# A change to a kernel

A Trainium2 kernel in raw Bass. Each change is traced through the code before it is run; then its result is given, and at the end why.

## The inputs

The reference program's inputs, by name, type and shape:

~~~text
x: float32 [16, 128, 256]
ctx_1024: float32 [16, 128, 256]
g_xattn: float32 [1]
g_ffn: float32 [1]
L0_xattn_ln_g: float32 [256]
L0_xattn_ln_b: float32 [256]
L0_xattn_cln_g: float32 [256]
L0_xattn_cln_b: float32 [256]
L0_xattn_Wq: float32 [256, 1024]
L0_xattn_Wkv: float32 [256, 128]
L0_xattn_Wo: float32 [1024, 256]
L0_xattn_Wff1: float32 [256, 2048]
L0_xattn_Wff2: float32 [1024, 256]
L0_ffn_gate_w: float32 [8, 256]
L0_ffn_up_w: float32 [8, 256, 256]
L0_ffn_up_b: float32 [8, 256]
L0_ffn_down_w: float32 [8, 256, 256]
L0_ffn_down_b: float32 [8, 256]
L0_ffn_sh_up_w: float32 [256, 256]
L0_ffn_sh_up_b: float32 [256]
L0_ffn_sh_down_w: float32 [256, 256]
L0_ffn_sh_down_b: float32 [256]
~~~

## The kernel

This version passes the check below. Parts that the changes do not touch are left out, as marked.

~~~python
from contextlib import ExitStack
import numpy as np
import concourse.bass as bass
from concourse import mybir
F32 = mybir.dt.float32
F32R = mybir.dt.float32r
I32 = mybir.dt.int32
ALU = mybir.AluOpType
ACT = mybir.ActivationFunctionType
AX = mybir.AxisListType
P = 128
NB, D = 16, 256
H, DH = 16, 64
FF = 1024
NE, HID = 8, 256
KT = D // P
NG = NB // 2
GT = 2 * P
NU = 8
NFF = FF // P
EPS = 1e-5
NEWTON = 3
LN_STEPS = 9 + 3 * NEWTON
RSQRT_GUESS = 0x5F3759DF
WO_T = H * DH // P
NEXT = ["K", "V", "QP0", "QP1"]
MIX_PRO = ["TXc", "TXx"] + NEXT
MIX_MID = ["FF0", "QP2", "FF1", "FF2", "QP3", "FF3", "FF4", "X1T", "FF5", "GL", "TXc", "FF6", "FF7",
           "TXx"] + NEXT
MIX_FIRST = [n for n in MIX_MID if n not in ("X1T", "GL")]
MIX_LAST = [n for n in MIX_MID if n not in ["TXc", "TXx"] + NEXT] + ["RK"]
def mix_index(name, g, first, last):
    if g is None:
        return MIX_PRO.index(name)
    if first:
        return len(MIX_PRO) + MIX_FIRST.index(name)
    base = len(MIX_PRO) + len(MIX_FIRST) - len(MIX_MID)
    return g * len(MIX_MID) + (base + (MIX_LAST if last else MIX_MID).index(name))
def ln_base(call):
    return call * LN_STEPS
def mix_bank(name, g, first, last):
    if g is None or first:
        return mix_index(name, g, first, last) % 3
    return (len(MIX_PRO) + len(MIX_FIRST) + (MIX_LAST if last else MIX_MID).index(name)) % 3
CHUNKS_A = ["wkv", "wq0", "wq1", "ff1_0", "ff2_0", "wo_0", "ff1_1", "ff1_2", "ff2_1", "wo_1", "ff1_3"]
EARLY = 6
CHUNK_SLOT = {0: [6], 1: [7], 2: [8], 3: [9], 4: [10]}
LO_ON_POOL = (2, 4, 5, 6, 7, 8, 9, 10)
NSTAGE = 4
NCA = len(CHUNKS_A)
NPOS = NE + 1
STEPS = 4
ST = 4 * P
TPS = ST // P
TILES = 2 * NB + NE - 1
WINDOW = 4
NWIN = (TILES + 1) // WINDOW
SHIFT = 3
assert (TILES - 3) % WINDOW == 0
NTOK = NB * P
REGION = NTOK + P
PAD_ROW = NE * REGION
NPAD = NE - 1
IDLE_ROW = PAD_ROW + NPAD * P
ROW = D + 2 * NE
AHEAD = 2 * GT + P
NTAB = 44
ROUTE_STEPS = 10
USE_X1T, USE_GL = 0, 1
USE_DOWN = [2, 4, 6, 8]
NUSE = 10
RING = 8
def program(nc, x, ctx_in, g_xattn, g_ffn, ln_g, ln_b, cln_g, cln_b, Wq, Wkv, Wo, Wff1, Wff2,
            gate_w, up_w, up_b, down_w, down_b, sh_up_w, sh_up_b, sh_down_w, sh_down_b, out):
    stack = ExitStack()
    with stack:
        def sb(name, shape, dt=F32):
            return stack.enter_context(nc.sbuf_tensor(name, shape, dt))
        def sem(name):
            return stack.enter_context(nc.semaphore(name))
# ... lines 81 to 92 left out
        ones, before = gate_t[:, 4 * NE:4 * NE + P], gate_t[:, 4 * NE + P:4 * NE + 2 * P]
# ... lines 94 to 97 left out
        NROW = 4 + NE + 1 + NE
# ... lines 99 to 103 left out
        norm_probs = sb("norm_probs", [P, 2, 1024])
# ... lines 105 to 137 left out
        def route(width, dt=F32):
            at = next(place_at)
            for _ in range(width // 2 - 1):
                next(place_at)
            t = routing[:, at:at + width]
            return t if dt == F32 else t.bitcast(dt)
# ... lines 144 to 160 left out
        def pairs(rows, k):
            return rows[:, :, D:ROW].rearrange("p t (e k) -> p t e k", k=2)[:, :, :, k:k + 1].rearrange(
                "p t e k -> p t (e k)")
# ... lines 164 to 193 left out
        slot_rows = nc.dram_tensor("slot_rows", (IDLE_ROW + 4 * P, ROW), F32).ap()
        bias_rows = nc.dram_tensor("bias_rows", (2, 2 * NE + 1, D), F32).ap()
        out_rows = out.rearrange("b p d -> (b p) d")
        bank = [stack.enter_context(nc.psum_tensor(f"bank{i}", [P, 512], F32)) for i in range(8)]
# ... lines 198 to 208 left out
        ring_hi_done = sem("ring_hi_done")
        ring_ready = sem("ring_ready")
# ... lines 211 to 279 left out
        y_copied = sem("y_copied")
# ... lines 281 to 289 left out
        def buffer(n):
            if n < NCA:
                i = n % NSTAGE
                return (stage[:, i, :] if i < 2 else spare[:, 0:1024] if i == 2 else slow_stage), i
            i = (0, 1, 3, 0, 1, 3, 2, 0, 1)[n - NCA]
            return (stage[:, i, :] if i < 2 else pr.rearrange("p s h n -> p (s h n)") if i == 2
                    else slow_stage), i
        def tile_loop(eng, step):
            for t in range(-2, WINDOW + 2):
                step(t, t % 4, None)
            with eng.Fori(1, (TILES - 3) // WINDOW - 1) as i:
                for j in range(WINDOW):
                    step(i * WINDOW + (2 + j), (2 + j) % 4, (i, j))
            for t in range(TILES - 1 - WINDOW, TILES + 2):
                step(t, t % 4, None)
        def runs(t):
            return not isinstance(t, int) or 0 <= t < TILES
        def chunk_split(n):
            c, (src, _) = CHUNKS_A[n], buffer(n)
            i = int(c[-1])
            if c.startswith("wq"):
                return src, wq[0][:, i, :], wq[1][:, i, :]
            if c.startswith("ff1"):
                w = [t.rearrange("p k (h n) -> p (k h) n", h=2)[:, :, 256 * i:256 * i + 256] for t in wf1]
                return src.rearrange("p (k n) -> p k n", k=4), w[0], w[1]
            w = [t[:, 4 * i:4 * i + 4, :] for t in (wf2 if c.startswith("ff2") else wo)]
            return src.rearrange("p (k n) -> p k n", k=4), w[0], w[1]
        def expert_split(c):
            dst = shared if c == 0 else experts[:, (c - 1) * 2048:c * 2048].rearrange("p (m k n) -> p m k n", m=4, k=KT)
            return buffer(NCA + c)[0].rearrange("p (m k n) -> p m k n", m=2, k=KT), dst
        def chunk_loads(n):
            s, _ = buffer(n)
            if n >= NCA:
                c = n - NCA
                s = s.rearrange("p (m k n) -> p m k n", m=2, k=KT)
                pair = (sh_up_w, sh_down_w) if c == 0 else (up_w[c - 1], down_w[c - 1])
# ... lines 326 to 332 left out
            if name.startswith("ff1"):
                src = Wff1.rearrange("(k p) (h n) -> p k h n", p=P, h=2)[:, :, :, 256 * i:256 * i + 256]
                dst = s.rearrange("p (k h n) -> p k h n", k=KT, h=2)
                return [(dst[:, k], src[:, k]) for k in range(KT)]
            w = Wff2 if name.startswith("ff2") else Wo
            return [(s.rearrange("p (k n) -> p k n", k=4), w.rearrange("(k p) n -> p k n", p=P)[:, 4 * i:4 * i + 4, :])]
        def stage_value(n):
            return 16 * sum(len(chunk_loads(m)) for m in range(n + 1) if buffer(m)[1] == buffer(n)[1])
        def landed(eng, n):
            eng.wait_ge(stage_full[buffer(n)[1]], stage_value(n))
        def split(eng, n):
            eng.wait_ge(chunk_split_done[n] if n < NCA else ring_ready, 1 if n < NCA else n - NCA + 1)
        def halves(bank_ap, two):
            return bank_ap[:, :].rearrange("p (a n) -> p a n", a=two)
        @block.sync
        def _(sp):
            def load_x(g):
                sp.dma_start(xs[:, 2 * g:2 * g + 2, :], x[2 * g:2 * g + 2].rearrange("b p d -> p b d")
                             ).then_inc(x_in[g], 16)
            def load_ctx(g):
                if g > 0:
                    sp.wait_ge(cnorm_done, g)
                sp.dma_start(ct[:, :, :], ctx_in[2 * g:2 * g + 2].rearrange("b p d -> p b d")
                             ).then_inc(ctx_loaded, 16)
            def load_chunk(n):
                buf = buffer(n)[1]
                before = [m for m in range(n) if buffer(m)[1] == buf]
                if before:
                    split(sp, before[-1])
                for dst, src in chunk_loads(n):
                    sp.dma_start(dst, src).then_inc(stage_full[buf], 16)
            load_ctx(0)
            load_x(0)
            for n in range(NCA):
                load_chunk(n)
                if n == EARLY - 1:
# ... lines 369 to 378 left out
            for c in range(3):
                load_chunk(NCA + c)
            for g in range(3, NG):
                load_ctx(g)
# ... lines 383 to 397 left out
            for c in range(3, 6):
                load_chunk(NCA + c)
            sp.wait_ge(pT_filled, NG * NU)
            load_chunk(NCA + 6)
            load_chunk(NCA + 7)
            sp.wait_ge(wo_done, NG * NU)
            for a in range(2):
                sp.dma_start(brow[a:a + 1, :].bitcast(F32),
                             bias_rows[a, 0:2 * NE].rearrange("(o r) d -> o (r d)", o=1)).then_inc(brow_in, 16)
            load_chunk(NCA + 8)
            def store_tiles(j):
                sp.wait_ge(dn_freed, USE_DOWN[j] + 2)
                sp.dma_start(out[2 + TPS * j:2 + TPS * j + TPS].rearrange("b p d -> p b d"), xs[:, TPS * j:TPS * j + TPS, :]
                             ).then_inc(written, 16)
            def load_tile(t, slot_of):
                packed = sp.value_load(tile_row[0:1, bass.ds(t, 1)], min_val=0, max_val=(IDLE_ROW // P) * 16 - 1)
                unit = sp.snap(packed >> 4)
                sp.dma_start(rows_g[:, slot_of, :], by_tile[bass.ds(unit, 1), :, 0:D].rearrange("a p n -> p (a n)")
                             ).then_inc(gathered[slot_of], 16)
                sp.dma_start(meta[:, bass.ds(t, 1), :].rearrange("p a n -> p (a n)"),
                             pairs_by_tile[bass.ds(unit, 1), :, bass.ds(packed & (NE - 1), 1), :].rearrange("a p e k -> p (a e k)")
                             ).then_inc(gathered[slot_of], 16)
# ... lines 420 to 437 left out
        def _(pool):
# ... lines 439 to 442 left out
            pool.dma_start(dbrow[0:1, :], sh_down_b.rearrange("(a n) -> a n", a=1)).then_inc(dbrow_in, 16)
            pool.dma_start(dbrow[1:NPOS, :], down_b).then_inc(dbrow_in, 16)
            pool.memset(ones.bitcast(F32), 1.0)
            pool.memset(chosen.bitcast(F32), 0.0)
# ... lines 447 to 456 left out
            def split_lo(n):
                src, hi, lo = chunk_split(n)
                pool.wait_ge(chunk_hi_done, n)
                pool.tensor_tensor(lo, src, hi.bitcast(F32), ALU.subtract).then_inc(chunk_split_done[n], 1)
            def transposed_lo(dst, count, ready):
                pool.wait_ge(tfh_done, count)
                pool.tensor_tensor(dst[1][:, :, :], tf[:, :, :], dst[0][:, :, :].bitcast(F32), ALU.subtract
                                   ).then_inc(ready, 1)
            def expert_lo(c):
                src, dst = expert_split(c)
                pool.wait_ge(ring_hi_done, c + 1)
                for m in range(2):
                    done = pool.tensor_tensor(dst[:, 2 * m + 1], src[:, m], dst[:, 2 * m].bitcast(F32), ALU.subtract)
                done.then_inc(ring_ready, 1)
            def send(rows, k):
                pool.indirect_dma_start(slot_rows[:, :], bass.IndirectOffsetOnAxis(ap=slot[:, k:k + 1], axis=0),
                                        rows[:, k // 2, :], None).then_inc(routed, 16)
            def iteration(g, first=False, last=False):
                for s in range(NU):
# ... lines 476 to 481 left out
                    pool.tensor_tensor(uT[1][:, s % 2, :], uf[:, :], uT[0][:, s % 2, :].bitcast(F32),
                                       ALU.subtract).then_inc(u_ready, 1)
                    if s == 0 and not first:
                        pool.wait_ge(slots_done, g)
# ... lines 486 to 513 left out
                    if s == 6 and last:
                        expert_lo(0)
                    if s == 7 and last:
                        expert_lo(1)
                    if first:
                        for n in CHUNK_SLOT.get(s, []):
                            split_lo(n)
                if not last:
                    transposed_lo(xnT, g * 2 + 4, xnT_ready)
                if first:
                    pool.memset(xrow[:, :, D:ROW], 0.0).then_inc(token_done, 1)
                    pool.wait_ge(token_done, 1)
                    pool.iota(tokens, [[P, 2], [0, NE]], base=0, channel_multiplier=1).then_inc(token_done, 1)
            split_lo(2)
            split_lo(4)
            split_lo(5)
            iteration(0, first=True)
            with pool.Fori(1, NG - 1) as g:
                iteration(g)
            iteration(NG - 1, last=True)
            expert_lo(2)
            expert_lo(3)
            pool.wait_ge(pads_stored, 16 * (NE + 1 + NPAD))
            pool.wait_ge(slots_done, NG)
            pool.wait_ge(row_copied, NG)
            pool.wait_ge(token_done, NG + 1)
            for k in range(4):
                send(xrow, k)
            for i in range(4):
                r = slice(32 * i, 32 * i + 32)
                pool.dma_start(out[0, r, :], pad_row[r, 0:D]).then_inc(y_added[i], 16)
            pool.wait_ge(slots_done, NG + 1)
            for k in range(4):
                send(xrow_last, k)
            pool.wait_ge(written, 16 * TPS)
            for t in range(TILES):
                pool.wait_ge(y_copied, t + 1)
                if t >= 1:
                    due = pool.value_load(turn[0:1, t:t + 1], min_val=0, max_val=16)
                if t >= 3:
                    pool.wait_ge(y_added[(t - 3) % 4], 16 * ((t - 3) // 4) + 32)
                if t >= 2:
                    pool.wait_ge(y_added[(t - 2) % 4], due + (16 * ((t - 2) // 4) + 16))
                if t >= 1:
                    pool.wait_ge(y_added[(t - 1) % 4], due + (16 * ((t - 1) // 4) + 16))
                else:
                    for i in range(4):
                        pool.wait_ge(y_added[i], 16)
                pool.sem_inc(send_steps, 1)
                at = (t % RING) * D
                pool.indirect_dma_start(out_rows, bass.IndirectOffsetOnAxis(ap=meta[:, t, 0:1].bitcast(I32), axis=0),
                                        ys[:, at:at + D], None, compute_op=ALU.add).then_inc(y_added[t % 4], 16)
            for i in range(4):
                pool.wait_ge(y_added[i], 16 * len(range(i, TILES, 4)) + 16)
        @block.scalar
        def _(act):
            for i, v in enumerate((ln_g, ln_b, cln_g, cln_b, sh_up_b)):
                act.dma_start(rows[i:i + 1, :], v.rearrange("(a n) -> a n", a=1)).then_inc(rows_in, 16)
            act.dma_start(rows[5:5 + NE, :], up_b).then_inc(rows_in, 16)
            act.dma_start(rows[5 + NE:NROW, :], gate_w).then_inc(rows_in, 16)
            for i, v in enumerate((g_xattn, g_ffn)):
                act.dma_start(gates_in[:, i:i + 1], v.rearrange("(a n) -> a n", a=1).broadcast_to((P, 1))
                              ).then_inc(gates_loaded, 16)
            def transposed_hi(name, g, first, last, dst):
                act.wait_ge(mix_freed, mix_index(name, g, first, last) + 1)
                act.activation(dst[:, :, :], tf[:, :, :], ACT.Copy).then_inc(tfh_done, 1)
            def keys_values_hi(g, first, last):
                b = mix_ps[mix_bank("K", g, first, last)]
# ... lines 582 to 592 left out
            def queries_hi(pair, g, first, last):
                b = mix_ps[mix_bank(f"QP{pair}", g, first, last)]
                act.wait_ge(mix_filled, mix_index(f"QP{pair}", g, first, last) + 1)
                act.activation(q[0][:, 2 * pair:2 * pair + 2, :], halves(b, 2), ACT.Copy).then_inc(qh_done, 1)
            def attended_hi(u, very_first):
                act.wait_ge(pv_filled, u + 1)
                if not very_first:
                    act.wait_ge(wo_done, u)
                v = pv_ps[:, :].rearrange("p (m a n) -> p m a n", m=2, a=2)
                for a in range(2):
                    r = slice(DH * a, DH * a + DH)
                    done = act.activation(oT[0][r, :, :], v[r, :, a, :], ACT.Copy)
                done.then_inc(oh_done, 1)
            def probs_hi(u, very_first):
                act.wait_ge(pT_filled, u + 1)
                if not very_first:
                    act.wait_ge(pv_filled, u)
                act.activation(pT[0][:, :], t_ps[:, :], ACT.Copy).then_inc(pTh_done, 1)
# ... lines 611 to 664 left out
            def x1_hi(g, b):
                act.activation(xmT[0][:, :, bass.ds(g * GT, GT)], halves(b, KT), ACT.Copy).then_inc(xmh_done, 1)
            def second_exp(g):
                act.wait_ge(gap_done, g + 1)
                act.activation(second, gap, ACT.Exp).then_inc(gexp_done, 1)
            def expert_hi(c):
                src, dst = expert_split(c)
                landed(act, NCA + c)
                act.activation(dst[:, 0::2], src, ACT.Copy).then_inc(ring_hi_done, 1)
            def split_hi(n):
                src, hi, _ = chunk_split(n)
                landed(act, n)
                act.activation(hi, src, ACT.Copy).then_inc(chunk_hi_done, 1)
            split_hi(1)
            split_hi(2)
# ... lines 680 to 694 left out
            def hidden_hi(step):
                for m in range(KT):
                    act.wait_ge(up_filled, step * KT + m + 1)
                    if step > 0:
                        act.wait_ge(h_ready, step * KT + m - KT + 1)
                    act.activation(hf[:, m, :], up_ps[2 * (step % 2) + m][:, :], ACT.Silu, bias=cols[:, m, 4:5]
                                   ).then_inc(silu_done, 1)
                    act.wait_ge(silu_done, step * KT + m + 1)
                    if m == 0 and step >= 2:
                        act.wait_ge(dn_filled, USE_DOWN[step - 2] + 2)
                    act.activation(hh[:, step % 2, 0, m, :], hf[:, m, :], ACT.Copy).then_inc(hh_done, 1)
# ... lines 706 to 722 left out
            def tile_step(t, c, loop):
                if runs(t):
                    act.wait_ge(tile_up_filled, t + 1)
                    if not (isinstance(t, int) and t < 2):
                        act.wait_ge(hT_filled, t - 1)
                    act.activation(hs[:, c % 2, :], bank[2 + c % 2][:, 0:HID], ACT.Silu).then_inc(tile_silu_done, 1)
                if runs(t + 2):
                    act.wait_ge(gT_filled, t + 3)
                    act.activation(xg[0][:, c % 2], halves(bank[c % 2], 4)[:, 0:2, :], ACT.Copy).then_inc(xgh_done, 1)
                if runs(t - 1):
                    act.wait_ge(hT_filled, t)
                    if not (isinstance(t, int) and t < 3):
                        act.wait_ge(tile_down_filled, t - 2)
                    act.activation(hsT[0][(c + 1) % 2][:, :, :], halves(bank[4 + (c + 1) % 2], 4)[:, 0:2, :], ACT.Copy
                                   ).then_inc(hTh_done, 1)
            tile_loop(act, tile_step)
        @block.vector
        def _(dve):
            def norm_step(call, k, lo, hi, g_ctx, g_x, g_x1, after):
# ... lines 742 to 747 left out
                if k < 3:
# ... lines 749 to 754 left out
                    else:
                        done = dve.memset(rt[:, c], 0.0)
                elif k == 3:
                    dve.tensor_tensor(mean[:, c], bn[:, c, 1], bn[:, c, 4], ALU.add)
                    dve.tensor_tensor(rt[:, c], bn[:, c, 1], bn[:, c, 4], ALU.subtract)
                    done = dve.tensor_tensor(var[:, c], bn[:, c, 2], bn[:, c, 5], ALU.add)
                elif k == 4:
                    done = dve.tensor_tensor(rt[:, c], rt[:, c], rt[:, c], ALU.mult)
                elif k == 5:
                    done = dve.scalar_tensor_tensor(var[:, c], rt[:, c], D / 4.0, var[:, c], ALU.mult, ALU.add)
                elif k == 6:
                    dve.tensor_scalar(mean[:, c], mean[:, c], 0.5, None, ALU.mult)
                    for at, a, b in ((slice(0, 2), 1.0, EPS), (slice(2, 4), 1.0 + EPS, EPS * EPS), (slice(4, 6), 1.0, EPS)):
                        if lo <= at.start < hi:
                            done = dve.tensor_scalar(var[:, at], var[:, at], a / D, b, ALU.mult, ALU.add)
                elif k == 7:
                    done = dve.tensor_scalar(rt[:, c].bitcast(I32), var[:, c].bitcast(I32), 1, None,
                                             ALU.logical_shift_right)
                elif k == 8:
                    done = dve.tensor_scalar(ry[:, c].bitcast(I32), rt[:, c].bitcast(I32), -1.0, float(RSQRT_GUESS),
                                             ALU.mult, ALU.add)
                elif k % 3 == 0:
                    done = dve.tensor_tensor(rt[:, c], ry[:, c], ry[:, c], ALU.mult)
                elif k % 3 == 1:
                    done = dve.scalar_tensor_tensor(rt[:, c], rt[:, c], -0.5, var[:, c], ALU.mult, ALU.mult)
                else:
                    done = dve.scalar_tensor_tensor(ry[:, c], rt[:, c], 1.5, ry[:, c], ALU.add, ALU.mult)
                done.then_inc(ln_step, 1)
            def norm_apply(call, tiles, dst, col, done):
                dve.wait_ge(ln_step, ln_base(call) + LN_STEPS)
                for i, t in enumerate(tiles):
                    last = dve.tensor_scalar(dst[:, i, :], t, mean[:, col + i:col + i + 1], ry[:, col + i:col + i + 1],
                                             ALU.subtract, ALU.mult)
                last.then_inc(done, 1)
            def x_tiles(g):
                return [xs[:, bass.ds(g * 2 + i, 1), :].rearrange("p a n -> p (a n)") for i in range(2)]
# ... lines 791 to 822 left out
            def queries_lo(pair, g, first, last, gn):
                b = mix_ps[mix_bank(f"QP{pair}", g, first, last)]
                dve.wait_ge(qh_done, gn * 4 + (pair + 1))
                dve.tensor_tensor(q[1][:, 2 * pair:2 * pair + 2, :], halves(b, 2),
                                  q[0][:, 2 * pair:2 * pair + 2, :].bitcast(F32), ALU.subtract).then_inc(mix_freed, 1)
            def early_lo(n):
                src, hi, lo = chunk_split(n)
                dve.wait_ge(chunk_hi_done, n)
                dve.tensor_tensor(lo, src, hi.bitcast(F32), ALU.subtract).then_inc(chunk_split_done[n], 1)
            for t in kz:
                last = dve.memset(t[:].bitcast(F32), 0.0)
# ... lines 834 to 855 left out
            for i, (name, dst, ready) in enumerate((("TXc", cnT, cnT_ready), ("TXx", xnT, xnT_ready))):
                transposed(name, None, False, False, 0)
                dve.wait_ge(tfh_done, i + 1)
                dve.tensor_tensor(dst[1], tf[:, :, :], dst[0].bitcast(F32), ALU.subtract).then_inc(ready, 1)
            early_lo(1)
            keys_values_lo(None, False, False, 0)
# ... lines 862 to 866 left out
            dve.wait_ge(gw_done, 1)
            dve.tensor_tensor(gw_t[:, 1], gate_cols, gw_t[:, 0].bitcast(F32), ALU.subtract).then_inc(gw_done, 1)
            dve.wait_ge(dbrow_in, 32)
            place = [t[:, 0, (NB - 2) * P:NB * P] for t in xmT]
# ... lines 871 to 877 left out
            def attended_lo(u):
                dve.wait_ge(oh_done, u + 1)
                v = pv_ps[:, :].rearrange("p (m a n) -> p m a n", m=2, a=2)
                for a in range(2):
                    r = slice(DH * a, DH * a + DH)
                    done = dve.tensor_tensor(oT[1][r, :, :], v[r, :, a, :], oT[0][r, :, :].bitcast(F32), ALU.subtract)
                done.then_inc(o_ready, 1)
            def x1_lo(g, b):
                at = bass.ds(g * GT, GT)
                dve.wait_ge(xmh_done, g + 1)
                return dve.tensor_tensor(xmT[1][:, :, at], halves(b, KT), xmT[0][:, :, at].bitcast(F32), ALU.subtract)
            def iteration(g, first=False, last=False):
                call = g + 1
                lo, hi = 4 if last else 0, 4 if first else 6
                at_step = 0
                def small_step():
                    nonlocal at_step
                    if at_step < LN_STEPS:
                        norm_step(call, at_step, lo, hi, None if last else g + 1, None if last else g + 1,
                                  None if first else g - 1, (xnorm_done, g + 1))
                    at_step += 1
                for s in range(NU + 2):
# ... lines 900 to 944 left out
                    if 1 <= s <= NU:
                        dve.wait_ge(pTh_done, u)
                        dve.tensor_tensor(pT[1][:, :], t_ps[:, :], pT[0][:, :].bitcast(F32), ALU.subtract
                                          ).then_inc(pT_ready, 1)
                    if s > 0:
# ... lines 950 to 1016 left out
            def take_logits(n, b):
                dve.wait_ge(lt_filled, n + 1)
                return dve.tensor_copy(lgt, b[:, GT:GT + 2 * NE].rearrange("p (t e) -> p t e", t=2))
            def best_logits(n):
                for t in range(2):
                    done = dve.max(top[:, t, :], lgt[:, t, :])
                done.then_inc(route_step, 1)
            def best_experts(n):
                dve.wait_ge(route_step, n * ROUTE_STEPS + 1)
                dve.tensor_tensor(gap, top[:, :, 1], top[:, :, 0], ALU.subtract).then_inc(gap_done, 1)
                for t in range(2):
                    done = dve.max_index(top_at[:, t, :], top[:, t, :], lgt[:, t, :])
                done.then_inc(route_step, 1)
            def expert_numbers(n):
                dve.wait_ge(route_step, n * ROUTE_STEPS + 2)
                dve.tensor_copy(top_e, top_at[:, :, 0:2]).then_inc(route_step, 1)
            def hot_choices(n):
                dve.wait_ge(route_step, n * ROUTE_STEPS + 3)
                dve.tensor_tensor(hot, top_e.unsqueeze(3).broadcast_to((P, 2, 2, NE)),
                                  iota_e.unsqueeze(1).unsqueeze(1).broadcast_to((P, 2, 2, NE)), ALU.is_equal
                                  ).then_inc(route_step, 1)
            def choose(n):
                dve.wait_ge(route_step, n * ROUTE_STEPS + 4)
                dve.tensor_tensor(chosen[:, 0:2 * NE].rearrange("p (t e) -> p t e", t=2), hot[:, :, 0, :], hot[:, :, 1, :],
                                  ALU.add).then_inc(chosen_done, 1)
            def choice_total(n):
                dve.wait_ge(gexp_done, n + 1)
                dve.tensor_scalar(total, second, 1.0, 1e-20, ALU.add, ALU.add).then_inc(route_step, 1)
            def choice_inverse(n):
                dve.wait_ge(route_step, n * ROUTE_STEPS + 5)
                dve.reciprocal(inverse, total).then_inc(route_step, 1)
            def choice_weights(n):
                dve.wait_ge(route_step, n * ROUTE_STEPS + 6)
                dve.tensor_scalar(weight[:, :, 0], inverse, gates[:, 1:2], None, ALU.mult)
                dve.scalar_tensor_tensor(weight[:, :, 1], second, gates[:, 1:2], inverse, ALU.mult, ALU.mult
                                         ).then_inc(route_step, 1)
            def weight_parts(n):
                dve.wait_ge(route_step, n * ROUTE_STEPS + 7)
                dve.tensor_tensor(weight8, weight.unsqueeze(3).broadcast_to((P, 2, 2, NE)), hot, ALU.mult
                                  ).then_inc(route_step, 1)
            def weight_sums(n, rows):
                dve.wait_ge(route_step, n * ROUTE_STEPS + 8)
                dve.tensor_tensor(pairs(rows, 1), weight8[:, :, 0, :], weight8[:, :, 1, :], ALU.add)
            def token_ranks(b):
                dve.tensor_tensor(rank, b[:, 0:2 * NE].rearrange("p (t e) -> p t e", t=2),
                                  taken.unsqueeze(1).broadcast_to((P, 2, NE)), ALU.add)
                return dve.tensor_copy(added, b[:, 2 * NE:3 * NE])
            def slot_parts(n):
                dve.tensor_tensor(taken, taken, added, ALU.add)
                dve.tensor_tensor(slots8, rank.unsqueeze(2).broadcast_to((P, 2, 2, NE)), hot, ALU.mult
                                  ).then_inc(route_step, 1)
            def slot_sums(n):
                dve.wait_ge(route_step, n * ROUTE_STEPS + 9)
                dve.tensor_reduce(slot_f, slots8, AX.X, ALU.add).then_inc(route_step, 1)
            def slot_numbers(n):
                dve.wait_ge(route_step, n * ROUTE_STEPS + 10)
                dve.tensor_copy(slot, slot_f.rearrange("p t c -> p (t c)")).then_inc(slots_done, 1)
            def residual(g):
                dve.wait_ge(wo_done, g * NU + NU)
                at = xs[:, bass.ds(g * 2, 2), :]
                dve.scalar_tensor_tensor(at, halves(out_ps, 2), gates[:, 0:1], at, ALU.mult, ALU.add
                                         ).then_inc(x1_done, 1)
# ... lines 1079 to 1086 left out
            def hidden_lo(step):
                for m in range(KT):
                    dve.wait_ge(hh_done, step * KT + m + 1)
                    dve.tensor_tensor(hh[:, step % 2, 1, m, :], hf[:, m, :], hh[:, step % 2, 0, m, :].bitcast(F32),
                                      ALU.subtract).then_inc(h_ready, 1)
            def add_shared(j):
                for pair in range(2):
                    use = USE_DOWN[j] + pair
                    at = xs[:, TPS * j + 2 * pair:TPS * j + 2 * pair + 2, :]
                    dve.wait_ge(dn_filled, use + 1)
                    dve.wait_ge(dn_freed, use)
                    dve.scalar_tensor_tensor(at, halves(dn_ps[use % 4], 2), gates[:, 1:2], at, ALU.mult, ALU.add
                                             ).then_inc(dn_freed, 1)
            links = 0
            def link(ins):
                nonlocal links
                links += 1
                ins.then_inc(table_step, 1)
                dve.wait_ge(table_step, links)
            def tables():
                link(dve.tensor_scalar(count_i.bitcast(I32), taken[0:1, :], P - 1.0, None, ALU.add))
                link(dve.tensor_scalar(count_t.bitcast(I32), count_i.bitcast(I32), 7, None, ALU.logical_shift_right))
                link(dve.scalar_tensor_tensor(ntiles, iota_e[0:1, :], -float(REGION // P), count_t.bitcast(I32),
                                              ALU.mult, ALU.add))
                link(dve.tensor_tensor(upto_n, upto, ntiles.unsqueeze(1).broadcast_to((1, NE, NE)), ALU.mult))
                link(dve.tensor_reduce(ends, upto_n, AX.X, ALU.add))
                ends_t = ends.unsqueeze(1).broadcast_to((1, NTAB, NE))
                link(dve.tensor_tensor(tile_cmp, iota_tile.unsqueeze(2).broadcast_to((1, NTAB, NE)), ends_t, ALU.is_ge))
                link(dve.tensor_reduce(tile_e, tile_cmp, AX.X, ALU.add))
                link(dve.tensor_tensor(tile_cmp, tile_cmp, ends_t, ALU.mult))
                link(dve.scalar_tensor_tensor(tile_unit, tile_e, float(REGION // P), iota_tile, ALU.mult, ALU.add))
                link(dve.tensor_reduce(tile_start, tile_cmp, AX.X, ALU.max))
                dve.tensor_scalar(tile_m, tile_e, NE - 1.0, None, ALU.min)
                link(dve.tensor_tensor(tile_unit, tile_unit, tile_start, ALU.subtract))
                dve.scalar_tensor_tensor(tile_row[:, 0:40], tile_unit[:, 0:40], 16.0, tile_m[:, 0:40], ALU.mult, ALU.add
                                         ).then_inc(tables_done, 1)
            def turn_table():
                n = TILES - 1
                link(dve.tensor_tensor(tile_new[:, 0:n], tile_e[:, 1:TILES], tile_e[:, 0:n], ALU.not_equal))
                link(dve.scalar_tensor_tensor(tile_new[:, 0:n], tile_e[:, 1:TILES], float(NE), tile_new[:, 0:n],
                                              ALU.is_lt, ALU.mult))
                dve.tensor_scalar(turn[:, 1:TILES], tile_new[:, 0:n], 16.0, None, ALU.mult)
                by_window = tile_m.rearrange("p (w k) -> p w k", k=WINDOW)
                link(dve.tensor_copy(pack, by_window[:, 0:NWIN, 0]))
                for k in range(1, WINDOW + 2):
                    link(dve.scalar_tensor_tensor(pack, by_window[:, k // WINDOW:k // WINDOW + NWIN, k % WINDOW],
                                                  float(1 << (SHIFT * k)), pack, ALU.mult, ALU.add))
                dve.tensor_copy(window, pack).then_inc(tables_done, 1)
            def expert_lo(c):
                src, dst = expert_split(c)
                dve.wait_ge(ring_hi_done, c + 1)
                dve.wait_ge(ring_ready, c)
                dve.tensor_tensor(dst[:, 1::2], src, dst[:, 0::2].bitcast(F32), ALU.subtract).then_inc(ring_ready, 1)
            g = NG - 1
            residual(g)
            dve.wait_ge(x1_done, NG)
            for k in range(LN_STEPS):
                norm_step(NG + 1, k, 4, 6, None, None, g, (x1norm_done, g))
            norm_apply(NG + 1, x_tiles(g), xrow_last[:, :, 0:D], 4, x1norm_done)
            hidden_lo(0)
            dve.wait_ge(dn_filled, USE_X1T + 1)
            x1_lo(g, dn_ps[USE_X1T % 4]).then_inc(dn_freed, 1)
            expert_lo(4)
            gl = dn_ps[USE_GL % 4]
            dve.wait_ge(dn_filled, USE_GL + 1)
            dve.tensor_copy(lgT_last, gl[0:NE, 0:GT]).then_inc(lgt_done, 1)
            hidden_lo(1)
            link(take_logits(g, gl))
            best_logits(g)
            best_experts(g)
            expert_numbers(g)
            hot_choices(g)
            choose(g)
            choice_total(g)
            choice_inverse(g)
            choice_weights(g)
            weight_parts(g)
            weight_sums(g, xrow_last)
            dve.wait_ge(ranks_filled, NG)
            token_ranks(gl[:, GT + 2 * NE:]).then_inc(dn_freed, 1)
            dve.wait_ge(dn_freed, USE_GL + 1)
            slot_parts(g)
            slot_sums(g)
            dve.wait_ge(routed, 64 * NG)
            slot_numbers(g)
            add_shared(0)
            expert_lo(5)
            hidden_lo(2)
            dve.wait_ge(pad_done, 3)
            dve.wait_ge(pads_stored, 16 * (NE + 1 + NPAD))
            tables()
            add_shared(1)
            turn_table()
            expert_lo(6)
            hidden_lo(3)
            expert_lo(7)
            add_shared(2)
            expert_lo(8)
            add_shared(3)
            def tile_step(t, c, loop):
                if runs(t + 2):
                    dve.wait_ge(xgh_done, t + 3)
                    dve.tensor_tensor(xg[1][:, c % 2], halves(bank[c % 2], 4)[:, 0:2, :], xg[0][:, c % 2].bitcast(F32),
                                      ALU.subtract).then_inc(xg_ready, 1)
                if runs(t - 1):
                    dve.wait_ge(hTh_done, t)
                    dve.tensor_tensor(hsT[1][(c + 1) % 2][:, :, :], halves(bank[4 + (c + 1) % 2], 4)[:, 0:2, :],
                                      hsT[0][(c + 1) % 2][:, :, :].bitcast(F32), ALU.subtract).then_inc(hT_ready, 1)
                if runs(t - 2):
                    dve.wait_ge(tile_down_filled, t - 1)
                    b = (c + 2) % 4
                    if isinstance(t, int):
                        n, weight = t - 2, meta[:, t - 2, 1:2]
                        y_at = slice((n % RING) * D, (n % RING) * D + D)
                        if n >= RING:
                            dve.wait_ge(y_added[n % 4], 16 * (n // 4))
                        elif n == RING // 2:
                            dve.wait_ge(ring_ready, NPOS)
                    else:
                        i, j = loop
                        weight = meta[:, bass.ds(i * WINDOW + j, 1), 1:2].rearrange("p a n -> p (a n)")
                        y_at = bass.ds(dve.snap((i & 1) * (WINDOW * D) + j * D), D)
                        dve.wait_ge(y_added[j], i * 16)
                    dve.tensor_scalar(ys[:, y_at], bank[6 + c % 2][:, 0:D], weight, None, ALU.mult).then_inc(y_copied, 1)
            tile_loop(dve, tile_step)
        @block.tensor
        def _(pe):
            def matmul3(ps, wts, mov, first, last):
                pe.matmul(ps, wts[1], mov[0], start=first, stop=False, skip_group_check=True)
                pe.matmul(ps, wts[0], mov[0], start=False, stop=False, skip_group_check=True)
                return pe.matmul(ps, wts[0], mov[1], start=False, stop=last, skip_group_check=True)
            def mix(name, g, first, last):
                n = mix_index(name, g, first, last)
                if not (isinstance(n, int) and n < 3):
                    pe.wait_ge(mix_freed, n - 2)
                return mix_ps[mix_bank(name, g, first, last)]
            def transposes(b, tiles):
                for i in range(2):
                    for k in range(KT):
                        done = pe.transpose(b[:, k * GT + i * P:k * GT + (i + 1) * P], tiles[:, i, k * P:(k + 1) * P],
                                            ident[:, :])
                return done
            def norm_T(name, g, first, last, gn):
                b = mix(name, g, first, last)
                isx = name == "TXx"
                pe.wait_ge(xnorm_done if isx else cnorm_done, gn + 1)
                transposes(b, xn[:, 0:2] if isx else xn[:, 2:4]).then_inc(mix_filled, 1)
            def keys(g, first, last, gn):
                b = mix("K", g, first, last)
                if g is not None and not first:
                    count_choices(b[:, GT:], g - 1).then_inc(ranks_filled, 1)
                pe.wait_ge(cnT_ready, gn + 1)
                for k in range(KT):
                    done = matmul3(b[:, 0:GT], [w[:, k, :] for w in wkk], [t[:, k, :] for t in cnT], k == 0, k == KT - 1)
                done.then_inc(mix_filled, 1)
            def values(g, first, last, gn):
                b = mix("V", g, first, last)
                for i in range(2):
                    for k in range(KT):
                        done = matmul3(b[:, i * GT:(i + 1) * GT], [t[:, k, i * P:(i + 1) * P] for t in cnT],
                                       [w[:, k, :].unsqueeze(1).broadcast_to((P, 2, P)) for w in wv],
                                       k == 0, k == KT - 1)
                done.then_inc(mix_filled, 1)
            def queries(pair, g, first, last, gn):
                b = mix(f"QP{pair}", g, first, last)
                pe.wait_ge(xnT_ready, gn + 1)
                for i in range(2):
                    m = 2 * pair + i
                    for k in range(KT):
                        done = matmul3(b[:, i * GT:(i + 1) * GT], [w[:, k, m * P:(m + 1) * P] for w in wq],
                                       [t[:, k, :] for t in xnT], k == 0, k == KT - 1)
                done.then_inc(mix_filled, 1)
            def logits(b, g):
                for k in range(KT):
                    done = matmul3(b[:, 0:GT], [w[k] for w in gw],
                                   [t[:, k, bass.ds(g * GT, GT)] for t in xmT], k == 0, k == KT - 1)
                return done
            def turn_logits(b, src):
                for t in range(2):
                    done = pe.transpose(b[:, GT + t * NE:GT + (t + 1) * NE], src[:, t * P:(t + 1) * P], ident[0:NE, 0:NE])
                done.then_inc(lt_filled, 1)
            def count_choices(b, n):
                pe.wait_ge(chosen_done, n + 1)
                pe.matmul(b[:, 0:3 * NE], before, chosen, start=True, stop=False, skip_group_check=True)
                pe.matmul(b[:, NE:3 * NE], ones, chosen[:, 0:2 * NE], start=False, stop=False, skip_group_check=True)
                return pe.matmul(b[:, 2 * NE:3 * NE], ones, chosen[:, 0:NE], start=False, stop=True,
                                 skip_group_check=True)
            def attend(u, s, very_first):
                pe.wait_ge(pT_ready, u + 1)
                if not very_first:
                    pe.wait_ge(o_ready, u)
                matmul3(pv_ps[:, :], [t[:, s % 2, :] for t in vv], [t[:, :] for t in pT], True, True
                        ).then_inc(pv_filled, 1)
            def project(u, s, last_of_group):
                pe.wait_ge(o_ready, u + 1)
                b = s % 2
                for m in range(2):
                    done = matmul3(out_ps[:, b * D:(b + 1) * D], [t[:, m, :] for t in oT],
                                   [w[:, 2 * (s // 2) + m, :] for w in wo], False, last_of_group)
                done.then_inc(wo_done, 1)
            def iteration(g, first=False, last=False):
                def chunk(n):
                    if first:
                        split(pe, n)
                for s in range(NU + 2):
                    u = g * NU + s
# ... lines 1293 to 1382 left out
            norm_T("TXx", None, False, False, 0)
            split(pe, 0)
            keys(None, False, False, 0)
            values(None, False, False, 0)
            split(pe, 1)
            split(pe, 2)
            queries(0, None, False, False, 0)
            queries(1, None, False, False, 0)
# ... lines 1391 to 1394 left out
            def down_bank(use):
                if use >= 4:
                    pe.wait_ge(dn_freed, use - 3)
                return dn_ps[use % 4]
            def add_bias(b, row):
                pe.matmul(b, pick, shared_brow if row is None else brow[:, bass.ds(row, D)], start=True, stop=False,
                          skip_group_check=True)
            def shared_up(j):
                for m in range(KT):
                    if j >= 2:
                        pe.wait_ge(silu_done, (j - 2) * KT + m + 1)
                    for k in range(KT):
                        done = matmul3(up_ps[2 * (j % 2) + m][:, :], [shared[:, a, k, m * P:(m + 1) * P] for a in range(2)],
                                       [t[:, k, j * ST:(j + 1) * ST] for t in xmT], k == 0, k == KT - 1)
                    done.then_inc(up_filled, 1)
            def shared_down(j, halves_of=(0, 1)):
                pe.wait_ge(h_ready, KT * j + KT)
                for pair in halves_of:
                    b = down_bank(USE_DOWN[j] + pair)
                    for i in range(2):
                        t = 2 * pair + i
                        add_bias(b[:, i * D:(i + 1) * D], None)
                        for k in range(KT):
                            done = matmul3(b[:, i * D:(i + 1) * D], [hh[:, j % 2, a, k, t * P:(t + 1) * P] for a in range(2)],
                                           [shared[:, 2 + a, k, 0:D] for a in range(2)], False, k == KT - 1)
                    done.then_inc(dn_filled, 1)
            def expert_w(e):
                def w(m, k, at, n):
                    return experts[:, bass.ds(e * 2048 + ((m * KT + k) * HID + at), n)]
                return w
            split(pe, NCA)
            pe.wait_ge(exp_done, NG * NU)
            shared_up(0)
            project(NG * NU - 1, NU - 1, True)
            pe.wait_ge(pT_ready, NG * NU)
            shared_up(1)
            shared_up(2)
            pe.wait_ge(mix_freed, len(MIX_PRO) + len(MIX_FIRST) + (NG - 2) * len(MIX_MID) + len(MIX_LAST))
            pe.wait_ge(x1norm_done, NG)
            transposes(down_bank(USE_X1T), xrow_last).then_inc(dn_filled, 1)
            gl = down_bank(USE_GL)
            pe.wait_ge(dn_freed, USE_X1T + 1)
            logits(gl, NG - 1).then_inc(dn_filled, 1)
            pe.wait_ge(shared_brow_in, 32)
            shared_down(0, (0,))
            pe.wait_ge(lgt_done, NG)
            turn_logits(gl, lgT_last)
            shared_down(0, (1,))
            count_choices(gl[:, GT + 2 * NE:], NG - 1).then_inc(ranks_filled, 1)
            shared_down(1)
            shared_up(3)
            shared_down(2)
            shared_down(3)
            experts_of = None
            def tile_step(t, c, loop):
                nonlocal experts_of
                k = loop[1] if loop else t - 2 if t < 2 else (t - 2) % WINDOW
                if loop is None and t == 0:
                    for n in range(NE):
                        split(pe, NCA + 1 + n)
                    pe.wait_ge(brow_in, 32)
                    pe.wait_ge(tables_done, 2)
                    pe.wait_ge(silu_done, KT * TPS)
                if loop is None and t == -2:
                    pe.wait_ge(silu_done, KT * (TPS - 1))
                if loop is None and t == 1:
                    pe.wait_ge(dn_freed, NUSE)
                if t == 0 if loop is None and t < WINDOW else k == 0:
                    w = loop[0] if loop else max(t - 2, 0) // WINDOW
                    experts_of = pe.value_load(window[0:1, bass.ds(w, 1)])
                if runs(t):
                    e = pe.snap((experts_of >> (SHIFT * (k + 2))) & (NE - 1))
                    b = bank[2 + c % 2][:, 0:HID]
                    pe.wait_ge(xg_ready, t + 1)
                    add_bias(b, e * D)
                    for kt in range(KT):
                        done = matmul3(b, [x[:, c % 2, kt, :] for x in xg], [expert_w(e)(a, kt, 0, HID) for a in range(2)],
                                       False, kt == KT - 1)
                    done.then_inc(tile_up_filled, 1)
                if runs(t + 2):
                    g = (c + 2) % 4
                    pe.wait_ge(gathered[g], loop[0] * 32 + 64 if loop else 32 * ((t + 2) // 4 + 1))
                    b = bank[c % 2]
                    for kt in range(KT):
                        done = pe.transpose(b[:, kt * P:(kt + 1) * P], rows_g[:, g, kt * P:(kt + 1) * P], ident[:, :])
                    done.then_inc(gT_filled, 1)
                if runs(t - 1):
                    pe.wait_ge(tile_silu_done, t)
                    b = bank[4 + (c + 1) % 2]
                    for kt in range(KT):
                        done = pe.transpose(b[:, kt * P:(kt + 1) * P], hs[:, (c + 1) % 2, kt * P:(kt + 1) * P], ident[:, :])
                    done.then_inc(hT_filled, 1)
                if runs(t - 2):
                    e = pe.snap((experts_of >> (SHIFT * k)) & (NE - 1))
                    b = bank[6 + c % 2][:, 0:D]
                    pe.wait_ge(hT_ready, t - 1)
                    if not (isinstance(t, int) and t < 4):
                        pe.wait_ge(y_copied, t - 3)
                    add_bias(b, e * D + NE * D)
                    for kt in range(KT):
                        done = matmul3(b, [x[c % 2][:, kt, :] for x in hsT],
                                       [expert_w(e)(2 + a, kt, 0, D) for a in range(2)], False, kt == KT - 1)
                    done.then_inc(tile_down_filled, 1)
            tile_loop(pe, tile_step)
_INS = ["x", "ctx_1024", "g_xattn", "g_ffn", "L0_xattn_ln_g", "L0_xattn_ln_b", "L0_xattn_cln_g", "L0_xattn_cln_b",
# ... lines 1500 to 1502 left out
def kernel(**inputs):
# ... lines 1504 to 1507 left out
    for name in _INS:
        a = np.ascontiguousarray(inputs[name])
        arrays[f"in_{name}"] = a
        args.append(nc.dram_tensor(f"in_{name}", a.shape, mybir.dt.from_np(a.dtype), kind="ExternalInput").ap())
    args.append(nc.dram_tensor("out_x", (4 + NB, P, D), F32, kind="ExternalOutput").ap())
# ... lines 1513 to 1516 left out
~~~

## The check

Each version is built for the chip and then run in the instruction-level simulator with its race detector on. The run must end, and the outputs must be finite and agree with the reference within bounds. A version can fail by a data race, a semaphore race, a deadlock, NaN or inf, wrong values, a read of memory that it has not written, or a refusal by the build. The simulator fills memory that was never written with NaN and refuses most reads of bytes that still belong to an earlier tile.

## Change 1, to the kernel above

~~~diff
--- before.py
+++ after.py
@@ -545,6 +545,8 @@
             pool.wait_ge(slots_done, NG + 1)
             for k in range(4):
                 send(xrow_last, k)
+            for c in range(4, NPOS):
+                expert_lo(c)
             pool.wait_ge(written, 16 * TPS)
             for t in range(TILES):
                 pool.wait_ge(y_copied, t + 1)
@@ -1132,11 +1134,6 @@
                     link(dve.scalar_tensor_tensor(pack, by_window[:, k // WINDOW:k // WINDOW + NWIN, k % WINDOW],
                                                   float(1 << (SHIFT * k)), pack, ALU.mult, ALU.add))
                 dve.tensor_copy(window, pack).then_inc(tables_done, 1)
-            def expert_lo(c):
-                src, dst = expert_split(c)
-                dve.wait_ge(ring_hi_done, c + 1)
-                dve.wait_ge(ring_ready, c)
-                dve.tensor_tensor(dst[:, 1::2], src, dst[:, 0::2].bitcast(F32), ALU.subtract).then_inc(ring_ready, 1)
             g = NG - 1
             residual(g)
             dve.wait_ge(x1_done, NG)
@@ -1146,7 +1143,6 @@
             hidden_lo(0)
             dve.wait_ge(dn_filled, USE_X1T + 1)
             x1_lo(g, dn_ps[USE_X1T % 4]).then_inc(dn_freed, 1)
-            expert_lo(4)
             gl = dn_ps[USE_GL % 4]
             dve.wait_ge(dn_filled, USE_GL + 1)
             dve.tensor_copy(lgT_last, gl[0:NE, 0:GT]).then_inc(lgt_done, 1)
@@ -1170,18 +1166,14 @@
             dve.wait_ge(routed, 64 * NG)
             slot_numbers(g)
             add_shared(0)
-            expert_lo(5)
             hidden_lo(2)
             dve.wait_ge(pad_done, 3)
             dve.wait_ge(pads_stored, 16 * (NE + 1 + NPAD))
             tables()
             add_shared(1)
             turn_table()
-            expert_lo(6)
             hidden_lo(3)
-            expert_lo(7)
             add_shared(2)
-            expert_lo(8)
             add_shared(3)
             def tile_step(t, c, loop):
                 if runs(t + 2):
@@ -1200,7 +1192,7 @@
                         y_at = slice((n % RING) * D, (n % RING) * D + D)
                         if n >= RING:
                             dve.wait_ge(y_added[n % 4], 16 * (n // 4))
-                        elif n == RING // 2:
+                        elif n == RING // 2 - 1:
                             dve.wait_ge(ring_ready, NPOS)
                     else:
                         i, j = loop
@@ -1450,8 +1442,6 @@
                 nonlocal experts_of
                 k = loop[1] if loop else t - 2 if t < 2 else (t - 2) % WINDOW
                 if loop is None and t == 0:
-                    for n in range(NE):
-                        split(pe, NCA + 1 + n)
                     pe.wait_ge(brow_in, 32)
                     pe.wait_ge(tables_done, 2)
                     pe.wait_ge(silu_done, KT * TPS)
@@ -1464,6 +1454,7 @@
                     experts_of = pe.value_load(window[0:1, bass.ds(w, 1)])
                 if runs(t):
                     e = pe.snap((experts_of >> (SHIFT * (k + 2))) & (NE - 1))
+                    pe.wait_ge(ring_ready, e + 2)
                     b = bank[2 + c % 2][:, 0:HID]
                     pe.wait_ge(xg_ready, t + 1)
                     add_bias(b, e * D)
~~~

### Trace

1. The hunks in the diff's order.
 - Pool tail: five `expert_lo(c)` calls, c = 4..8, go in between the `xrow_last` sends and `wait_ge(written, 64)`. They touch `buffer(NCA+c)`, the low slots of `experts`, `ring_hi_done` and `ring_ready`.
 - DVE: the definition of `expert_lo` and its five calls go. The waits on `ring_hi_done` and `ring_ready` inside them go too.
 - DVE tile step: the wait `ring_ready >= NPOS` moves from n == 4 to n == 3.
 - PE t == 0: eight `split` waits go (`ring_ready` 2..9).
 - PE per tile: `wait_ge(ring_ready, e + 2)` comes in before the up projection.

2. Values of `ring_ready`. Pool increments it for c = 0, 1 (last iteration, s = 6, 7), then 2, 3, then 4..8, ending at 9 = NPOS. Each call makes two `tensor_tensor` instructions and only the second increments. Does that increment cover the first instruction? The Trainium skill's GPSIMD page states that each core starts instruction N+1 as soon as it finishes its share of N, and an instruction completes only when all eight cores are done. Every core's share of the first is therefore finished when the second completes. The second writes `dst[:, 3]` from `src[:, 1]`, and reads nothing that the first wrote, so that page's warning about reading another core's partitions does not apply.

3. Semaphore race on `ring_ready`? Before, Pool and DVE both incremented it, and DVE's `wait_ge(ring_ready, c)` ordered them. Now every increment comes from Pool. The value k+1 can only mean that chunk k is done. Removing DVE's wait leaves no second incrementer to order.

4. Operand legality. `expert_split(4)` gives `experts[:, 6144:8192]` and a source in stage 1. `expert_split(8)` gives `experts[:, 14336:16384]`, also with a source in stage 1. c = 6 reads the `pr` view. No PSUM is involved, and the shapes are those Pool handles for c = 1..3. For c >= 1 the destination is (m=4, k=2, 256), so `dst[:, 2*m+1]` matches `src[:, m]`.

5. The PE wait against the data. `split(pe, NCA+1+e)` waits for `ring_ready >= e+2`, the same value as the new line. At t = 0, k = -2, the shift is 0: tile 0. At t = 1, k = -1, the shift is 3. At t = 5, k = 3, the shift is 15, field 5 of window 0. At t = 6, the loop has i = 1, j = 0, so w = 1 and the shift is 6: tile 4+2 = 6. In the tail at t = 38, k = 0, w = 9, the shift is 6: tile 38. The expert waited for is the expert used.
 Down weights at t-2: tile t-2 passed its own `e + 2` wait earlier in PE's stream, and `ring_ready` never falls. The high parts are covered as well, since Pool waits for `ring_hi_done >= c+1` before it subtracts.
 The largest value is 7 + 2 = 9, which Pool reaches. A register-valued wait already exists on PE in `loop[0] * 32 + 64`, so the form is not new.

6. Is `experts_of` loaded before the new wait? At t = 0, `tables_done >= 2` comes first, then `value_load`, then `snap`, then the wait. The order holds.

7. Circular wait through SP? Buffers for c = 0..8 are 0,1,3,0,1,3,2,0,1. The load of c = 7 needs `ring_ready >= 4`, from Pool before its sends. The load of c = 8 needs `ring_ready >= 5`, now given only after Pool passes `slots_done >= NG+1`. That wait needs DVE's `slot_numbers(g)`, which needs `routed >= 64*NG` (Pool's `xrow` sends, before it), `ranks_filled >= NG` and `lgt_done` (PE and DVE), and `gexp_done` (ACT's `second_exp`).
 PE up to `count_choices` waits for `h_ready`, `dn_freed`, `shared_brow_in` and `lgt_done`, and for no ring value above 1. SP's `store_tiles` come after the c = 8 load, and nothing in the DVE chain up to `slot_numbers` waits for them.
 The question left is whether ACT issues `expert_hi(8)` before `second_exp(g)`: ACT would then wait for a load that waits for Pool. That order lies in ACT lines left out. On the printed side, DVE consumed c = 8 after `add_shared(2)`, late in its stream; that suggests a late place and does not prove it.

8. Circular wait through Pool's tail? `expert_lo(8)` needs ACT's c = 8, which needs the load, which needs `expert_lo(4)`, earlier on Pool. `written >= 64` comes from the four `store_tiles`, gated by `dn_freed`; add_shared on DVE does not wait for Pool's new work. DVE at n = 3 waits for `ring_ready >= 9`, and Pool reaches 9 before it waits for any `y_copied`. That path terminates.

9. Where does DVE's ring wait fire? Static t runs -2..5 at the start, so n = 0..3. The loop runs i = 1..7, t = 6..33, with n not an int. The tail has t = 34..40, n = 32..38, all >= RING. So n == 4 was never an int: the former wait was never emitted. At n == 3 it is emitted, before slot 3 and before the loop's first slot, `(1 & 1)*1024 + 0` = slot 4. The shift by one is what makes the wait exist.

10. Are `ys` slots 0..2 safe? Before, PE's t = 0 waits put every low split ahead of tile 0. Now tile 0's own wait may ask for only `ring_ready` >= 2, and DVE writes `ys` words 0..767 while Pool may still read chunks 7 and 8. This is a race if those words share stage 0. The definition of `ys` is left out. The only half-ring guard was at the middle, where the upper 1024 words begin, which suggests, but does not prove, that the lower half needed no guard of its own. `norm_probs` is [P, 2, 1024], exactly 2048 words, and its name fits `xn` in one half and `pr` in the other. Under that layout slots 4..7 cover chunk 6's source, which `ring_ready >= 9` protects, and slots 0..2 cover `xn`, which no expert chunk uses. A `ys` over `stage` would have needed a guard for both halves.

11. Other DVE or SP writes that leaned on the removed order: the tables followed `expert_lo(5)`, whose source is `slow_stage`, and SP's tile loads read `tile_row`, which those tables write. If `rows_g` or a table shares `slow_stage`, `tables_done` no longer proves that chunk 5 was read. Those allocations and SP's waits before `load_tile` are left out. No printed line makes them overlap. `hs` and `hsT` stand likewise: printed accesses show no common bytes with a chunk buffer.

12. The DMA side on Pool: the `xrow_last` sends are outstanding while `expert_lo(4)` runs. It writes only `experts`, which the sends do not read, and reads stage 1.

13. Weighing. The counts, the increments and the expert-to-wait mapping all agree, and the printed lines form no cycle. The riskiest new access is DVE's `ys` write against Pool's late reads of chunks 6..8. It is closed for slots 3 and up by `dve.wait_ge(ring_ready, NPOS)` at n == 3, and for the lower slots by the likely layout over `norm_probs`. Should it fail, a data race over a shared buffer is the first candidate, then a deadlock through ACT's order. The forecast is a pass, with moderate confidence.

Verdict before the run: it passes the check (chance of passing: 66 in 100).

### Result

The version passed the check. It also gave the right result on a Trainium2 chip.

## Why change 1 passed

A near version failed with a data race:

~~~text
RaceCondition: Single-core race (core 0)
WRITE(norm_probs) without proper synchronization with prior op READ(norm_probs) which is Pool instruction #243, but this WRITE is only synchronized with Pool instructions through #240.
Prior Instruction I-926 :  PL TensorTensor wait:S[ring_hi_done]>=7 out=[dt.float32r@weights_set+12800:[[20480, 128], [1, 512]]] in=[dt.float32@norm_probs_set+1024:[[2048, 128], [1, 512]], dt.float32@weights_set+12288:[[20480, 128], [1, 512]]] op=AluOpType.subtract 
[cut]
~~~

From that version to this one:

~~~diff
--- before.py
+++ after.py
@@ -1193,5 +1193,5 @@
                         if n >= RING:
                             dve.wait_ge(y_added[n % 4], 16 * (n // 4))
-                        elif n == RING // 2:
+                        elif n == RING // 2 - 1:
                             dve.wait_ge(ring_ready, NPOS)
                     else:
~~~

The riskiest access is DVE's `ys` write against Pool's late low splits. The old kernel's `n == RING // 2` wait was never emitted. Static trips give `n` = 0..3 and 32..38, and in the `Fori` `t` is not an int. What protected `ys` there was DVE's own `ring_ready` waits in the low splits of chunks 4 to 8 and PE's eight `split` waits before tile 0. The change moves those splits to Pool and replaces PE's waits with `ring_ready >= e + 2`, so a tile can finish while Pool still reads a later chunk.

The near version kept `n == RING // 2`. Its message names Pool's `TensorTensor` after `S[ring_hi_done]>=7`, which is c = 6, reading `norm_probs` from word 1024. The unsynchronized WRITE's instruction is not printed. It is likely DVE's `ys` write at loop slot 4, `(1 & 1) * 1024 + 0`.

With `n == RING // 2 - 1` the wait is emitted at `n` = 3 and asks for `ring_ready >= NPOS` = 9. DVE's queue is in order, so every later `ys` write follows Pool's ninth increment. Slots 0 to 2 stay unguarded, and the passing run reports no race there. The deciding rule, that a Python-time test on `n` emits nothing for trips inside the loop, comes from the code; the message confirms the unordered write.

The trace in hindsight. The forecast was right. Step 9 decided it: it showed that the wait at `n` = 4 was never emitted and that `n` = 3 comes just before loop slot 4. Step 10 guessed the layout of `ys` and `pr` over `norm_probs`; the near message confirms that chunk 6 is read at word 1024 and makes the `ys` overlap likely. Step 7 left ACT's order of `expert_hi(8)` and `second_exp` open, and step 11 left sharing with `slow_stage` open; both rested on left-out lines, and the pass shows neither a deadlock nor a race. Step 12 also rests on an unprinted allocation of `xrow_last`.

To carry over. When a blanket wait before a loop is narrowed to a per-item wait, find every reuse of the source buffers that the blanket wait also covered. Run the Python-time condition of the guard meant to replace it over the static trips, to see that it is emitted at all.
